# A change to a kernel

A Trainium2 kernel in raw Bass. Each change is traced through the code before it is run; then its result is given, and at the end why.

## The inputs

From the reference program:

~~~python
kernel_name = 'mk_conv_attn_hybrid_d4_conv_nchw256_r2_224a0c'
~~~

The reference program's inputs, by name, type and shape:

~~~text
x: float32 [4, 128, 32, 32]
L0_conv_theta_w: float32 [64, 128]
L0_conv_theta_b: float32 [64]
L0_conv_phi_w: float32 [64, 128]
L0_conv_phi_b: float32 [64]
L0_conv_g_w: float32 [64, 128]
L0_conv_g_b: float32 [64]
L0_conv_w_w: float32 [128, 64]
L0_conv_w_b: float32 [128]
L0_conv_gamma: float32 [128]
L0_conv_beta: float32 [128]
L1_conv_experts: float32 [8, 128, 128, 3, 3]
L1_conv_w_r1: float32 [128, 32]
L1_conv_b_r1: float32 [32]
L1_conv_w_r2: float32 [32, 8]
L1_conv_b_r2: float32 [8]
L1_conv_w_f1: float32 [16, 32]
L1_conv_b_f1: float32 [32]
L1_conv_w_f2: float32 [32, 1]
L1_conv_b_f2: float32 [1]
L2_attn_W_attn: float32 [128, 384]
L2_attn_W_proj: float32 [128, 128]
L2_ffn_attention_mask: float32 [8, 1, 1, 2048]
L2_ffn_wr: float32 [128, 1]
L2_ffn_br: float32 [1]
L2_ffn_w1: float32 [128, 512]
L2_ffn_b1: float32 [512]
L2_ffn_w2: float32 [512, 128]
L2_ffn_b2: float32 [128]
L3_attn_Wcq: float32 [128, 48]
L3_attn_q_norm_w: float32 [48]
L3_attn_Wq_nope: float32 [48, 512]
L3_attn_Wq_rope: float32 [48, 512]
L3_attn_Wckv: float32 [128, 32]
L3_attn_kv_norm_w: float32 [32]
L3_attn_Wk_nope: float32 [32, 512]
L3_attn_Wv: float32 [32, 512]
L3_attn_Wk_rope: float32 [128, 32]
L3_attn_W_imp: float32 [128, 1]
L3_attn_Wsel_k: float32 [128, 1024]
L3_attn_Wsel_v: float32 [128, 512]
L3_attn_Wwin_k: float32 [128, 1024]
L3_attn_Wwin_v: float32 [128, 512]
L3_attn_Wgate: float32 [128, 3]
L3_attn_Wproj: float32 [512, 128]
L3_ffn_gate_w: float32 [128, 8]
L3_ffn_gate_b: float32 [8]
L3_ffn_w1: float32 [8, 128, 512]
L3_ffn_b1: float32 [8, 512]
L3_ffn_w2: float32 [8, 512, 128]
L3_ffn_b2: float32 [8, 128]
~~~

## The kernel

This version passes the check below. Parts that the changes do not touch are left out, as marked.

~~~python
import itertools
import numpy as np
import concourse.bass as bass
from concourse import mybir
from contextlib import ExitStack
F32 = mybir.dt.float32
F32R = mybir.dt.float32r
BF16 = mybir.dt.bfloat16
U32 = mybir.dt.uint32
ALU = mybir.AluOpType
ACT = mybir.ActivationFunctionType
AX = mybir.AxisListType
B, C, HW, N = 4, 128, 32, 1024
# ... lines 14 to 484 left out
def norm_scalar(nc, act, s, b, P, XC, ln):
    act.wait_ge(s["ln_var"], b + 1)
    nc.scalar.activation(ln["sd"][:, :], ln["va"][:, :], ACT.Sqrt).then_inc(s["ln_std"], 1)
    for h in range(2):
        act.wait_ge(s["xt_ready"], b * 2 + h + 1)
        nc.scalar.activation(XC[:, h * HALF:(h + 1) * HALF], P[h], ACT.Copy).then_inc(s["xc_ready"], 1)
# ... lines 491 to 580 left out
        self.bank = {st: n % 3 for n, st in enumerate(jobs)}
# ... lines 582 to 590 left out
def stage_attn2(nc, keep, PS, P, T, ident, identb, masks, turned, d, rows_in):
    with ExitStack() as ctx:
# ... lines 593 to 596 left out
        XC = sb("XC", [C, N])
# ... lines 598 to 612 left out
        s = {n: keep.enter_context(nc.semaphore("a2_" + n)) for n in (*count, "ld", "ready", "stat", "inverse", "scaled",
# ... lines 614 to 631 left out
        with nc.Block() as block:
            @block.sync
            def _(sp):
                sp.dma_start(WA[:, :], d["W_attn"]).then_inc(s["ld"], 16)
                sp.dma_start(WP[:, :], d["W_proj2"]).then_inc(s["ld"], 16)
# ... lines 637 to 646 left out
                sp.wait_ge(s["ld"], 32)
                sp.wait_ge(rows_in, 32)
            @block.gpsimd
            def _(pool):
# ... lines 651 to 661 left out
                nc.gpsimd.memset(ones[:, :], 1.0).then_inc(s["ready"], 1)
                nc.gpsimd.memset(zero[:, :], 0.0).then_inc(s["ready"], 1)
                pool.wait_ge(s["ready"], 4)
# ... lines 665 to 670 left out
            def _(pe):
# ... lines 672 to 758 left out
                for st in course.steps:
# ... lines 760 to 762 left out
                    if st == ("qk", 0, 0, 0):
                        pe.wait_ge(s["scaled"], 1)
                        pe.wait_ge(s["ld"], 32)
                    elif st == ("turn", 0, 0):
                        pe.wait_ge(s["ready"], 4)
# ... lines 768 to 837 left out
            def _(dve):
# ... lines 839 to 901 left out
                nc.vector.memset(NM[:, :, :, :].bitcast(F32), 0.0).then_inc(s["ready"], 1)
                nc.vector.tensor_copy(identr[:, :], ident[:, :]).then_inc(s["ready"], 1)
                for st in course.steps:
# ... lines 905 to 907 left out
                    elif what == "xn":
                        normed_tokens(st[1])
                        if st[1] == 0:
                            dve.wait_ge(s["ld"], 32)
# ... lines 912 to 930 left out
RANK_STEPS = 5
# ... lines 932 to 935 left out
def rank_tensor_earlier(nc, pe, s, b, rk, bank):
    pe.wait_ge(s["beats"], b * NT + NT)
    for t in range(1, NT):
        for e in range(t):
            last = nc.tensor.matmul(bank[:, t:t + 1], rk["junk"][:, e, t * 128:(t + 1) * 128], rk["one"][:, :],
                                    start=(e == 0), stop=(e == t - 1))
    last.then_inc(s["beaten"], 1)
# ... lines 943 to 947 left out
def rank_vector(nc, dve, s, b, rk, below):
    row, col, cnt, junk = rk["row"], rk["col"], rk["cnt"], rk["junk"]
    dve.wait_ge(s["rk"], b * RANK_STEPS + 1)
# ... lines 951 to 957 left out
def rank_vector_end(nc, dve, s, b, rk, earlier):
    cnt = rk["cnt"]
    dve.wait_ge(s["rk"], b * RANK_STEPS + 2)
    nc.vector.tensor_tensor(rk["rank"][:, :], cnt[:, 0, :], cnt[:, 1, :], ALU.add).then_inc(s["rk"], 1)
    dve.wait_ge(s["rk"], b * RANK_STEPS + 3)
    dve.wait_ge(s["beaten"], b + 1)
    nc.vector.tensor_tensor(rk["rank"][:, 1:], rk["rank"][:, 1:], earlier[:, 1:NT], ALU.subtract).then_inc(s["rk"], 1)
    dve.wait_ge(s["rk"], b * RANK_STEPS + 4)
    nc.vector.tensor_tensor(rk["rank"][:, :], rk["rank"][:, :], rk["least"][:, :], ALU.is_lt).then_inc(s["rk"], 1)
    dve.wait_ge(s["rk"], b * RANK_STEPS + 5)
# ... lines 968 to 978 left out
def stage_ffn3(nc, keep, PS, P, T, ident, upto_tri, d, slots, out):
    with ExitStack() as ctx:
# ... lines 981 to 985 left out
        XC = sb("XC", [C, 2, N])
# ... lines 987 to 1009 left out
        names = ("ld", "stat", "var", "std", "inv", "normed", "beside", "xt_ready", "xc_ready", "one", "lg_ready", "shifted", "exp",
# ... lines 1011 to 1017 left out
        with nc.Block() as block:
            @block.sync
            def _(sp):
                for dst, src in ((gw[:, :], d["gate_w"]), (gb[:, :], d["gate_b"].broadcast_to([128, E3])),
# ... lines 1022 to 1024 left out
                    sp.dma_start(dst, src).then_inc(s["ld"], 16)
# ... lines 1026 to 1070 left out
            def _(pe):
# ... lines 1072 to 1129 left out
                pe.wait_ge(s["ld"], 96)
# ... lines 1131 to 1199 left out
            def _(dve):
# ... lines 1201 to 1297 left out
                dve.wait_ge(s["ld"], 96)
# ... lines 1299 to 1327 left out
SMALL = QR_ + KR_ + VD + 3
# ... lines 1329 to 1331 left out
def stage_middle(nc, keep, P, T, ident, lohi, below, tri, latents, d):
    with ExitStack() as ctx:
# ... lines 1334 to 1337 left out
        fln, frk = norm_tiles(sf), rank_tiles(sf)
        FXNs = [sf("XN%d" % i, [128, NT, C]) for i in range(2)]
        FXCs = [sf("XC%d" % i, [C, N]) for i in range(2)]
        wr, wrr, br = sf("wr", [C, 1]), sf("wrr", [C, 128]), sf("br", [128, 1])
        w1, b1 = sf("w1", [C, F]), sf("b1", [128, 4])
        w2, b2 = sf("w2", [128, 4, C]), sf("b2", [128, C])
        H, Y, gate = sf("H", [128, 4, N]), sf("Y", [128, NT, C]), sf("gate", [128, NT])
        f = {n: keep.enter_context(nc.semaphore("f2_" + n)) for n in NORM_SEMS + (
            "ld", "wrr_ready", "row_ready", "row_copied", *RANK_SEMS, "gated", "h_ready", "h_done", "y_ready", "y_scaled",
            "t_plus_x", "t_done")}
        jobs = [(m, half) for half in range(2) for m in range(4)]
        halves = [slice(0, HALF), slice(HALF, N)]
        ln, rk = norm_tiles(sb), rank_tiles(sb)
        XCs = [sb("XC%d" % i, [C, N]) for i in range(2)]
        CF, XS, row = sb("CF", [CKW + QR_, N]), sb("XS", [C, KEEP3]), rk["row"]
        CKS = sb("CKS", [128, N], F32R)
        XNs, SEL = [sb("XN%d" % i, [128, NT, C]) for i in range(2)], sb("SEL", [128, NT, KEEP3])
        SQ, CK = sb("SQ", [128, NT, QR_ + KR_]), sb("CK", [128, NT, CKW + QR_])
        SMs = [sb("SM%d" % i, [128, NT, SMALL]) for i in range(2)]
        CK2 = sb("CK2", [128, NT, 2, CKW])
        t1, t2 = sb("t1", [128, NT, VD]), sb("t2", [128, NT, VD])
        WS, wimp, wimpr = sb("WS", [C, SMALL]), sb("wimp", [C, 1]), sb("wimpr", [C, 128])
        ms = sb("ms", [128, 3, 2, NT])
        nw = sb("nw", [128, QR_ + KR_])
        gss = [sb("gs%d" % i, [128, 6, 3]) for i in range(2)]
        mean, ones = sb("mean", [128, 128]), sb("ones", [128, 128])
        iota, posn, cu = sb("iota", [128, KEEP3]), sb("posn", [128, NT]), sb("cu", [128, 2, NT + 8])
        cosT, sinT = sb("cosT", [128, NT, VD]), sb("sinT", [128, NT, VD])
        s = {n: keep.enter_context(nc.semaphore("l3_" + n)) for n in NORM_SEMS + (
            "ld", "ready", "sm_ready", "sm_copied", "row_ready", "row_copied", *RANK_SEMS, "sel", "selt_ready", "gsum", "gmean",
            "gsub", "gexp", "gate", "rms", "rms_std", "latent", "lt_ready", "lt_copied", "onehot", "xs_ready", "xs_copied",
            "ck_twice", "ckt_ready", "ckt_round", "ckt_split", "pos", "archived")}
        ARCHIVE = 16 * 5
        shared, rows, hidden = P[0:2], P[2:4], P[4:6]
        outs = (P[6], P[5])
        kept, earlier, earlier2 = P[7][:, 0:KEEP3], P[7][:, 256:256 + NT], P[7][:, 272:272 + NT]
        means, counts, totals = P[7][:, 288:291], P[7][:, 304:304 + NT], P[7][:, 304 + NT:304 + 2 * NT]
        with nc.Block() as block:
            @block.sync
            def _(sp):
                for dst, src in ((wr[:, :], d["wr"]), (br[:, :], d["br"].broadcast_to([128, 1])), (w1[:, :], d["w1"]),
                                 (b1[:, :], d["b1"]), (w2[:, :, :], d["w2"]), (b2[:, :], d["b2"].broadcast_to([128, C])),
                                 (frk["least"][:, :], d["least2"].broadcast_to([128, NT]))):
                    sp.dma_start(dst, src).then_inc(f["ld"], 16)
                for dst, src in ((WS[:, :], d["w_small"]), (wimp[:, :], d["w_imp"]), (nw[:, :], d["norm_w"].broadcast_to([128, 80])),
                                 (cosT[:, :, :], d["cos"]), (sinT[:, :, :], d["sin"]),
                                 (iota[:, :], d["iota"].broadcast_to([128, 256])),
                                 (rk["least"][:, :], d["least3"].broadcast_to([128, NT]))):
                    sp.dma_start(dst, src).then_inc(s["ld"], 16)
                for b in range(B):
                    entry, XC, gs = latents[b, :, :], XCs[b % 2], gss[b % 2]
                    sp.wait_ge(s["archived"], (b + 1) * ARCHIVE)
                    sp.wait_ge(s["xc_ready"], b * 2 + 2)
                    sp.wait_ge(s["ld"], 112)
                    sp.dma_start(entry[:, 0:N], XC[:, :]).then_inc(s["archived"], 16)
                    sp.wait_ge(s["lt_copied"], b * 2 + 2)
                    sp.dma_start(entry[0:CKW + QR_, N:2 * N], CF[:, :]).then_inc(s["archived"], 16)
                    sp.wait_ge(s["gate"], b * 5 + 5)
                    sp.dma_start(entry[:, 3 * N + KEEP3:3 * N + KEEP3 + 3], gs[:, 5, :]).then_inc(s["archived"], 16)
                    sp.wait_ge(s["ckt_split"], b * 2 + 2)
                    sp.dma_start(entry[:, 2 * N:3 * N], CKS[:, :].bitcast(F32)).then_inc(s["archived"], 16)
                    sp.wait_ge(s["xs_copied"], b + 1)
                    sp.dma_start(entry[:, 3 * N:3 * N + KEEP3], XS[:, :]).then_inc(s["archived"], 16)
                sp.wait_ge(s["archived"], (B + 1) * ARCHIVE)
            @block.gpsimd
            def _(pool):
                nc.gpsimd.memset(ones[:, :], 1.0).then_inc(s["ready"], 1)
                nc.gpsimd.memset(mean[:, :], 1.0 / N).then_inc(s["ready"], 1)
                nc.gpsimd.memset(cu[:, :, 0:8], 0.0).then_inc(s["ready"], 1)
                for b in range(B):
                    for g in range(2):
                        pool.wait_ge(f["ln_done"], b * 2 + g + 1)
                        t = T[:, bass.ds(b * NT + 4 * g, 4), :]
                        nc.gpsimd.tensor_tensor(t, t, FXNs[b % 2][:, 4 * g:4 * g + 4, :], ALU.add).then_inc(f["t_plus_x"], 1)
            @block.tensor
            def _(pe):
                def feed_rows(b):
                    pe.wait_ge(f["xc_ready"], b * 2 + 2)
                    if b:
                        pe.wait_ge(f["rk"], (b - 1) * RANK_STEPS + 1)
                    if b >= 2:
                        pe.wait_ge(s["rk"], (b - 2) * RANK_STEPS + 1)
                    for h in range(2):
# ... lines 1421 to 1427 stand in the diff
                        if k < 2 and b >= 2:
                            pe.wait_ge(s["ckt_split"], (b - 1) * 2)
                        if b or k >= 2:
# ... lines 1431 to 1436 stand in the diff
                            pe.wait_ge(f["h_done"], b * 8 + 8)
                        elif b:
                            pe.wait_ge(f["y_scaled"], b * 4 - 3)
                        for t in range(4):
                            for m in range(4):
                                k = (4 * g + t) * 128
                                last = nc.tensor.matmul(outs[g][:, t * 128:(t + 1) * 128], H[:, m, k:k + 128],
                                                        w2[:, m, :], start=(m == 0), stop=(m == 3))
                        last.then_inc(f["y_ready"], 1)
                def project(b):
                    XC = XCs[b % 2]
                    pe.wait_ge(s["xc_ready"], b * 2 + 2)
                    for half in range(2):
                        for t in range(4):
                            c = (4 * half + t) * 128
                            last = nc.tensor.matmul(shared[half][:, t * 128:t * 128 + SMALL], XC[:, c:c + 128], WS[:, :],
                                                    start=True, stop=True)
                        last.then_inc(s["sm_ready"], 1)
                    if b + 1 < B:
                        pe.wait_ge(f["rk"], (b + 1) * RANK_STEPS + 1)
                    else:
                        pe.wait_ge(s["rk"], (b - 1) * RANK_STEPS + 1)
                    for h in range(2):
                        nc.tensor.matmul(rows[h], wimpr[:, :], XC[:, halves[h]], start=True, stop=True).then_inc(s["row_ready"], 1)
                    pe.wait_ge(s["row_copied"], b * 2 + 2)
                    rank_tensor_columns(nc, pe, s, b, rk, rows, ident)
                def gate_means(b):
                    pe.wait_ge(s["gsum"], b + 1)
                    if b:
                        pe.wait_ge(s["pos"], (b - 1) * 3 + 1)
                    nc.tensor.matmul(means, mean[:, :], gss[b % 2][:, 0, :], start=True, stop=True).then_inc(s["gmean"], 1)
                def latent_rows(b):
                    pe.wait_ge(s["sm_copied"], b * 2 + 2)
                    if b + 2 < B:
                        pe.wait_ge(f["xc_ready"], (b + 2) * 2 + 2)
                    pe.wait_ge(s["latent"], b + 1)
                    for half in range(2):
                        for t in range(4):
                            last = nc.tensor.transpose(shared[half][0:CKW + QR_, t * 128:(t + 1) * 128],
                                                       CK[:, 4 * half + t, :], ident[:, :])
                        last.then_inc(s["lt_ready"], 1)
                    pe.wait_ge(s["ck_twice"], b + 1)
                    if b + 1 < B:
                        pe.wait_ge(f["h_done"], (b + 1) * 8 + 8)
                        pe.wait_ge(f["y_scaled"], (b + 1) * 4 + 2)
                    else:
                        pe.wait_ge(s["ckt_split"], b * 2)
                    for half in range(2):
                        for t in range(4):
                            last = nc.tensor.transpose(hidden[half][:, t * 128:(t + 1) * 128],
                                                       CK2[:, 4 * half + t, :, :].rearrange("p r c -> p (r c)"), ident[:, :])
                        last.then_inc(s["ckt_ready"], 1)
                def selected(b):
                    if b:
                        pe.wait_ge(s["xs_copied"], b)
                    rank_tensor_earlier(nc, pe, s, b, rk, earlier2)
# ... lines 1493 to 1498 stand in the diff
                    last.then_inc(s["xs_ready"], 1)
                norm_tensor(nc, pe, f, 0, shared, FXNs[0], ident)
# ... lines 1501 to 1509 stand in the diff
                    if i:
# ... lines 1511 to 1520 stand in the diff
                        if i:
                            pe.wait_ge(s["sm_copied"], i * 2)
                        norm_tensor(nc, pe, f, i + 1, shared, FXNs[(i + 1) % 2], ident)
                    if i:
                        gate_means(i - 1)
# ... lines 1526 to 1532 stand in the diff
                def feed_rows(b):
                    if b:
                        act.wait_ge(f["rk"], (b - 1) * RANK_STEPS + 2)
                    for h in range(2):
                        act.wait_ge(f["row_ready"], b * 2 + h + 1)
                        nc.scalar.activation(frk["row"][:, halves[h]], rows[h], ACT.Identity, bias=br[:, 0:1]).then_inc(f["row_copied"], 1)
                def feed(b):
                    for k, (m, half) in enumerate(jobs):
                        act.wait_ge(f["h_ready"], b * 8 + k + 1)
                        nc.scalar.activation(H[:, m, halves[half]], hidden[k % 2], ACT.Gelu_apprx_tanh, bias=b1[:, m:m + 1])\
                            .then_inc(f["h_done"], 1)
                def projected(b):
                    for half in range(2):
                        act.wait_ge(s["sm_ready"], b * 2 + half + 1)
                        nc.scalar.activation(SMs[b % 2][:, 4 * half:4 * half + 4, :],
                                             shared[half].rearrange("p (t c) -> p t c", t=4)[:, :, 0:SMALL], ACT.Copy)\
                            .then_inc(s["sm_copied"], 1)
                    if b:
                        act.wait_ge(s["rk"], (b - 1) * RANK_STEPS + 2)
                    for h in range(2):
                        act.wait_ge(s["row_ready"], b * 2 + h + 1)
                        nc.scalar.activation(row[:, halves[h]], rows[h], ACT.Copy).then_inc(s["row_copied"], 1)
                def latent_rows(b):
                    act.wait_ge(s["rms"], b * 5 + 4)
                    nc.scalar.activation(ms[:, 1, :, :], ms[:, 0, :, :], ACT.Sqrt).then_inc(s["rms_std"], 1)
                    act.wait_ge(s["archived"], (b + 1) * ARCHIVE)
                    act.wait_ge(s["latent"], b + 1)
                    nc.scalar.activation(CK2[:, :, :, :], CK[:, :, None, 0:CKW].broadcast_to([128, NT, 2, CKW]), ACT.Copy)\
                        .then_inc(s["ck_twice"], 1)
                    for half in range(2):
                        act.wait_ge(s["lt_ready"], b * 2 + half + 1)
                        nc.scalar.activation(CF[:, halves[half]], shared[half][0:CKW + QR_, :], ACT.Copy).then_inc(s["lt_copied"], 1)
# ... lines 1565 to 1576 stand in the diff
                    if i + 1 < B:
                        norm_scalar(nc, act, f, i + 1, shared, FXCs[(i + 1) % 2], fln)
                    if i:
                        latent_rows(i - 1)
                    if i + 1 < B:
                        feed_rows(i + 1)
# ... lines 1583 to 1588 stand in the diff
            def _(dve):
                def feed(b):
                    rank_vector_end(nc, dve, f, b, frk, earlier)
                    nc.vector.tensor_tensor(gate[:, :], frk["rank"][:, :], frk["col"][:, :], ALU.mult).then_inc(f["gated"], 1)
                    dve.wait_ge(f["gated"], b + 1)
                    for g in range(2):
                        dve.wait_ge(f["y_ready"], b * 2 + g + 1)
                        nc.vector.tensor_tensor(Y[:, 4 * g:4 * g + 4, :], outs[g].rearrange("p (t c) -> p t c", t=4),
                                                b2[:, None, :].broadcast_to([128, 4, C]), ALU.add).then_inc(f["y_scaled"], 1)
                    for g in range(2):
                        y = Y[:, 4 * g:4 * g + 4, :]
                        dve.wait_ge(f["y_scaled"], b * 4 + g + 1)
                        nc.vector.tensor_tensor(y, y, gate[:, 4 * g:4 * g + 4, None].broadcast_to([128, 4, C]), ALU.mult)\
                            .then_inc(f["y_scaled"], 1)
                    dve.wait_ge(f["t_plus_x"], b * 2 + 2)
                    for g in range(2):
                        dve.wait_ge(f["y_scaled"], b * 4 + g + 3)
                        t = T[:, bass.ds(b * NT + 4 * g, 4), :]
                        nc.vector.tensor_tensor(t, t, Y[:, 4 * g:4 * g + 4, :], ALU.add).then_inc(f["t_done"], 1)
                def feed_norm(b):
                    if b >= 2:
                        dve.wait_ge(f["t_plus_x"], (b - 1) * 2)
                    norm_vector(nc, dve, f, b, T, FXNs[b % 2], fln)
                def small(b):
                    SM, gs = SMs[b % 2], gss[b % 2]
                    dve.wait_ge(s["sm_copied"], b * 2 + 2)
                    nc.vector.tensor_reduce(gs[:, 0, :], SM[:, :, SMALL - 3:].rearrange("p t c -> p c t"), AX.X, ALU.add)\
                        .then_inc(s["gsum"], 1)
                    nc.vector.tensor_tensor(SQ[:, :, :], SM[:, :, 0:QR_ + KR_], SM[:, :, 0:QR_ + KR_], ALU.mult).then_inc(s["rms"], 1)
                    dve.wait_ge(s["rms"], b * 5 + 1)
                    nc.vector.tensor_reduce(ms[:, 2, 0, :], SQ[:, :, 0:QR_], AX.X, ALU.add).then_inc(s["rms"], 1)
                    nc.vector.tensor_reduce(ms[:, 2, 1, :], SQ[:, :, QR_:], AX.X, ALU.add).then_inc(s["rms"], 1)
                    dve.wait_ge(s["rms"], b * 5 + 3)
                    nc.vector.tensor_scalar(ms[:, 0, 0, :], ms[:, 2, 0, :], 1.0 / QR_, 1e-6, ALU.mult, ALU.add)
                    nc.vector.tensor_scalar(ms[:, 0, 1, :], ms[:, 2, 1, :], 1.0 / KR_, 1e-6, ALU.mult, ALU.add).then_inc(s["rms"], 1)
                    kr = SM[:, :, QR_ + KR_:QR_ + KR_ + VD]
                    nc.vector.tensor_tensor(t1[:, :, :], kr, cosT[:, :, :], ALU.mult)
                    nc.vector.tensor_tensor(t2[:, :, 0:16], kr[:, :, 16:], sinT[:, :, 0:16], ALU.mult)
                    nc.vector.tensor_tensor(t2[:, :, 16:], kr[:, :, 0:16], sinT[:, :, 16:], ALU.mult)
                    rank_vector_columns(nc, dve, s, b, rk, rows)
                def latent(b):
                    SM, gs = SMs[b % 2], gss[b % 2]
                    dve.wait_ge(s["rms_std"], b + 1)
                    nc.vector.reciprocal(ms[:, 2, :, :], ms[:, 1, :, :]).then_inc(s["rms"], 1)
                    dve.wait_ge(s["rms"], b * 5 + 5)
                    nc.vector.tensor_tensor(t1[:, :, :], t1[:, :, :], t2[:, :, :], ALU.add)
                    nc.vector.tensor_tensor(CK[:, :, KR_ + VD:], SM[:, :, 0:QR_],
                                            ms[:, 2, 0, :, None].broadcast_to([128, NT, QR_]), ALU.mult)
                    nc.vector.tensor_tensor(CK[:, :, 0:KR_], SM[:, :, QR_:QR_ + KR_],
                                            ms[:, 2, 1, :, None].broadcast_to([128, NT, KR_]), ALU.mult).then_inc(s["gate"], 1)
                    dve.wait_ge(s["gate"], b * 5 + 1)
                    nc.vector.tensor_scalar(CK[:, :, KR_:KR_ + VD], t1[:, :, :], 1.0 / H3, None, ALU.mult)
                    nc.vector.tensor_tensor(CK[:, :, KR_ + VD:], CK[:, :, KR_ + VD:],
                                            nw[:, None, 0:QR_].broadcast_to([128, NT, QR_]), ALU.mult)
                    nc.vector.tensor_tensor(CK[:, :, 0:KR_], CK[:, :, 0:KR_],
                                            nw[:, None, QR_:].broadcast_to([128, NT, KR_]), ALU.mult).then_inc(s["latent"], 1)
                    dve.wait_ge(s["gmean"], b + 1)
                    nc.vector.tensor_reduce(gs[:, 1, 0:1], means, AX.X, ALU.max).then_inc(s["gate"], 1)
                    dve.wait_ge(s["gate"], b * 5 + 2)
                    nc.vector.tensor_scalar(gs[:, 2, :], means, gs[:, 1, 0:1], None, ALU.subtract).then_inc(s["gsub"], 1)
                def selected(b):
                    gs = gss[b % 2]
                    for half in range(2):
                        dve.wait_ge(s["ckt_round"], b * 2 + half + 1)
                        cks = CKS[:, halves[half]]
                        nc.vector.scalar_tensor_tensor(out=cks, in0=cks.bitcast(F32), scalar=lohi[:, 0:1], in1=hidden[half],
                                                       op0=ALU.mult, op1=ALU.add).then_inc(s["ckt_split"], 1)
                    dve.wait_ge(s["gexp"], b + 1)
                    nc.vector.tensor_reduce(gs[:, 4, 0:1], gs[:, 3, :], AX.X, ALU.add).then_inc(s["gate"], 1)
                    dve.wait_ge(s["gate"], b * 5 + 3)
                    nc.vector.reciprocal(gs[:, 4, 1:2], gs[:, 4, 0:1]).then_inc(s["gate"], 1)
                    dve.wait_ge(s["gate"], b * 5 + 4)
                    dve.wait_ge(s["archived"], (b + 1) * ARCHIVE)
                    nc.vector.tensor_scalar(gs[:, 5, :], gs[:, 3, :], gs[:, 4, 1:2], None, ALU.mult).then_inc(s["gate"], 1)
                    rank_vector_end(nc, dve, s, b, rk, earlier2)
                    dve.wait_ge(s["selt_ready"], b + 1)
                    nc.vector.tensor_copy(cu[:, 0, 8:], totals).then_inc(s["sel"], 1)
                    for k, sh in enumerate((1, 2, 4)):
                        dve.wait_ge(s["sel"], b * 4 + 1 + k)
                        nc.vector.tensor_tensor(cu[:, (k + 1) % 2, 8:], cu[:, k % 2, 8:], cu[:, k % 2, 8 - sh:8 + NT - sh], ALU.add)\
                            .then_inc(s["sel"], 1)
                    dve.wait_ge(s["sel"], b * 4 + 4)
                    nc.vector.tensor_tensor(posn[:, :], counts, cu[:, 1, 7:7 + NT], ALU.add).then_inc(s["pos"], 1)
                    dve.wait_ge(s["pos"], b * 3 + 1)
                    nc.vector.tensor_tensor(posn[:, :], posn[:, :], rk["rank"][:, :], ALU.mult).then_inc(s["pos"], 1)
# ... lines 1674 to 1679 stand in the diff
                nc.vector.memset(rk["one"][:, :], 1.0).then_inc(s["archived"], ARCHIVE)
                nc.vector.memset(frk["one"][:, :], 1.0)
# ... lines 1682 to 1699 stand in the diff
                    if 0 < i and i + 1 < B:
                        feed_norm(i + 1)
                    if i:
                        small(i - 1)
                        latent(i - 1)
                        rank_vector(nc, dve, s, i - 1, rk, below)
                        selected(i - 1)
ROOM = 6 * 1024
ZS = 6
ROWS = 3 * QUAD
REACH = 64
GROUPS = ("s", "w0", "w1", "q0", "w2", "q1", "w3", "q2", "q3")
FINAL = B * NQ - 1
class Count:
    def __init__(self, events, credit=0):
        ahead = [key for key, early in events if early]
        self.at = {key: n for n, (key, _) in enumerate(events)}
        self.early = {key: n for n, key in enumerate(ahead)}
        self.total, self.credit, self.base = len(events), credit, credit + len(ahead)
        owned = [n for n, (_, early) in enumerate(events) if not early]
        self.last_owned = max(owned) if owned else -1
        self.alone = {events[n][0]: at for at, n in enumerate(owned)}
        assert len(self.at) == len(events)
    def now(self, key, q):
        if q is None:
            return self.credit + self.early[key] + 1 if key in self.early else None
        if isinstance(q, int):
            return self.base + self.alone[key] + 1
        return self.base + self.at[key] + 1
    def past(self, key, q):
        if q is None:
            return None
        assert key not in self.early or self.at[key] >= self.last_owned, key
        value = self.base + self.at[key] + 1 - self.total
        assert value >= 1, key
        return value
def attention_tiles():
    halves, per, tiles = range(N // HALF), HALF // 128, []
    for p in halves:
        own = [(2, (per * p + i) * 128, i * 128, min(128 + REACH, HALF - i * 128), 0) for i in range(per)]
        tiles.append(own[0::2] + ([(2, (per * p - 1) * 128, 0, REACH, 1)] if p else []) + own[1::2])
        tiles.append([(1, 0, 0, HALF, None), (1, 128, 0, HALF, None)])
    for p in halves:
        tiles.append([(0, j * 128, 0, HALF, None) for j in range(per * p)] +
                     [(0, (per * p + i) * 128, i * 128, HALF - i * 128, 2) for i in range(per)])
    return tiles
ORDER = """
wk tr.q2 tr.q3 split.tr.q2 split.tr.q3
score.4.0
score.4.1 v.v1.0 near.4.0
score.4.2
score.4.3
score.5.0 +load.next near.4.1 near.4.2 near.4.3
score.5.1 near.5.0
score.5.2
score.5.3 near.5.1 near.5.2 v.v1.1 near.5.3 near.6.0 value.4.4 near.6.1 near.6.2 near.6.3 turn.0.2 near.7.0 value.5.5 add.7 near.7.1 near.7.2 k1.0 near.7.3
score.6.0 split.k1.0 k1.1 sum.1 norm.1 turn.0.3 k1.2 split.k1.1 split.k1.2
score.6.1 k1.3 split.k1.3
score.7.0
score.7.1
score.8.0 far.0.0 value.6.6 value.7.7 value.8.8 far.1.0 far.1.1
score.9.0 far.2.0 far.2.1 far.2.2 turn.1.0 far.2.3
score.9.1 far.3.0 far.3.1 ysum.1 far.3.2
score.10.0 far.3.3
score.11.0 far.4.0 far.4.1
score.11.1
score.11.2 far.4.2 far.4.3
score.11.3 double.k0 far.4.4 far.5.0 +load.own far.5.1 value.9.9 value.10.10 value.11.11 add.8 far.5.2 far.5.3 add.9 add.10 add.11 add.12 add.13 add.14 add.15
score.12.0 far.5.4 turn.1.1 far.5.5 join.4 far.6.0
score.12.1 far.6.1
score.12.2
score.12.3 far.6.2 far.6.3
score.13.0
score.13.1 far.6.4 far.6.5 join.5 sum.2 norm.2 +a.s
score.13.2
score.13.3 +rot.s far.6.6 far.6.7 value.12.12 add.16 sum.3 norm.3 value.13.13 +a.w0 +rot.w0 join.6 far.7.0
score.14.0 far.7.1
score.14.1
score.14.2
score.14.3
# ... lines 1780 to 1908 left out
        self.bank = {key: n % 3 for n, (key, _) in enumerate(self.jobs)}
# ... lines 1910 to 1930 left out
def stage_heads(nc, keep, PS, P, T, ident, identb, masks, turned, latents, d, slots, emptied):
    with ExitStack() as ctx:
# ... lines 1933 to 1950 left out
        XC, CF, XS = sb("XC", [C, N]), sb("CF", [CKW + QR_, N]), sb("XS", [C, KEEP3])
# ... lines 1952 to 1967 left out
        s = {n: keep.enter_context(nc.semaphore("a3_" + n)) for n in (*plan.sem, "ready", "ld", "projection", "rows")}
# ... lines 1969 to 1997 left out
        with nc.Block() as block:
            @block.sync
            def _(sp):
                def load(name, g, b, q, at):
                    entry = latents[bass.ds(b, 1), :, :].rearrange("b p n -> (b p) n")
                    if name == "next":
                        if q is not None:
                            after(sp, q, at, ("filled", plan.jobs[-1][0]))
                            sp.wait_ge(s["ready"], 7)
# ... lines 2007 to 2012 left out
                    else:
                        after(sp, q, at, ("copied", ("v", "v1", 1)), ("copied", ("k1", 3)))
                        sp.wait_ge(s["ready"], 7)
# ... lines 2016 to 2040 left out
                sp.dma_start(angles[:, :, :, :], d["angles"]).then_inc(s["ld"], 16)
# ... lines 2042 to 2052 left out
            def _(pool):
# ... lines 2054 to 2091 left out
                nc.gpsimd.memset(ones[:, :], 1.0).then_inc(s["ready"], 1)
                nc.gpsimd.memset(zero[:, :], 0.0).then_inc(s["ready"], 1)
# ... lines 2094 to 2101 left out
            def _(pe):
# ... lines 2103 to 2279 left out
                pe.wait_ge(s["ready"], 7)
# ... lines 2281 to 2360 left out
            def _(dve):
# ... lines 2362 to 2458 left out
                nc.vector.memset(WQ[0:CKW, :], 0.0).then_inc(s["ready"], 1)
                nc.vector.memset(WKL[:, :, :].bitcast(F32), 0.0).then_inc(s["ready"], 1)
                nc.vector.memset(WV[:, :], 0.0).then_inc(s["ready"], 1)
                nc.vector.memset(NM[:, :, :].bitcast(F32), 0.0).then_inc(s["ready"], 1)
                for n, name in enumerate(name for name in plan.sem if plan.sem[name][1].credit):
                    nc.vector.memset(MX[:, n // 8, n // 4 % 2, n % 4:n % 4 + 1], 0.0).then_inc(s[name], plan.sem[name][1].credit)
                nc.vector.tensor_copy(identr[:, :], ident[:, :]).then_inc(s["ready"], 1)
                dve.wait_ge(s["ld"], 16)
                dve.wait_ge(s["ready"], 7)
# ... lines 2468 to 2475 left out
        PS = ctx.enter_context(nc.psum_tensor("PS", [128, 8, HALF], F32))
# ... lines 2477 to 2480 left out
        identb, both = sb("identb", [128, 128], BF16), sb("masks", [128, 7, 128], BF16)
# ... lines 2482 to 2577 left out
~~~

## The check

Each version is built for the chip and then run in the instruction-level simulator with its race detector on. The run must end, and the outputs must be finite and agree with the reference within bounds. A version can fail by a data race, a semaphore race, a deadlock, NaN or inf, wrong values, a read of memory that it has not written, or a refusal by the build. The simulator fills memory that was never written with NaN and refuses most reads of bytes that still belong to an earlier tile.

## Change 1, to the kernel above

~~~diff
--- before.py
+++ after.py
@@ -1421,7 +1421,7 @@
                         nc.tensor.matmul(rows[h], wrr[:, :], FXCs[b % 2][:, halves[h]], start=True, stop=True).then_inc(f["row_ready"], 1)
                     pe.wait_ge(f["row_copied"], b * 2 + 2)
                     rank_tensor_columns(nc, pe, f, b, frk, rows, ident)
-                def feed(b):
+                def feed_hidden(b):
                     for k, (m, half) in enumerate(jobs):
                         if k < 2 and b:
                             pe.wait_ge(f["y_scaled"], b * 4 - 2)
@@ -1431,6 +1431,7 @@
                             pe.wait_ge(f["h_done"], b * 8 + k - 1)
                         nc.tensor.matmul(hidden[k % 2], w1[:, m * 128:(m + 1) * 128], FXCs[b % 2][:, halves[half]],
                                          start=True, stop=True).then_inc(f["h_ready"], 1)
+                def feed_out(b):
                     for g in range(2):
                         pe.wait_ge(f["h_done"], b * 8 + 4 * g + 4)
                         if g == 1:
@@ -1493,6 +1494,8 @@
                     pe.wait_ge(s["rk"], b * RANK_STEPS + 5)
                     nc.tensor.matmul(counts, tri[:, :], rk["rank"][:, :], start=True, stop=True)
                     nc.tensor.matmul(totals, ones[:, :], rk["rank"][:, :], start=True, stop=True).then_inc(s["selt_ready"], 1)
+                    if b + 2 < B:
+                        feed_hidden(b + 2)
                     pe.wait_ge(s["onehot"], b + 1)
                     for t in range(NT):
                         last = nc.tensor.matmul(kept, XNs[b % 2][:, t, :], SEL[:, t, :], start=(t == 0), stop=(t == NT - 1))
@@ -1501,9 +1504,15 @@
                 pe.wait_ge(f["ld"], 112)
                 pe.wait_ge(f["wrr_ready"], 1)
                 feed_rows(0)
+                feed_hidden(0)
                 for i in range(B + 1):
                     if i < B:
-                        feed(i)
+                        feed_out(i)
+                        if i:
+                            pe.wait_ge(f["rk"], (i - 1) * RANK_STEPS + 4)
+                        if i >= 2:
+                            pe.wait_ge(s["xs_copied"], i - 1)
+                        rank_tensor_earlier(nc, pe, f, i, frk, earlier)
                     if i == 1:
                         pe.wait_ge(s["ready"], 4)
                         pe.wait_ge(s["ld"], 112)
@@ -1511,10 +1520,6 @@
                         if i >= 2:
                             pe.wait_ge(s["lt_copied"], (i - 1) * 2)
                         norm_tensor(nc, pe, s, i - 1, shared, XNs[(i - 1) % 2], ident)
-                    if i < B:
-                        if i:
-                            pe.wait_ge(f["rk"], (i - 1) * RANK_STEPS + 4)
-                        rank_tensor_earlier(nc, pe, f, i, frk, earlier)
                     if i:
                         project(i - 1)
                     if i + 1 < B:
@@ -1526,7 +1531,9 @@
                         latent_rows(i - 1)
                     if i + 1 < B:
                         feed_rows(i + 1)
-                    if i:
+                    if i == 0:
+                        feed_hidden(1)
+                    else:
                         selected(i - 1)
             @block.scalar
             def _(act):
@@ -1565,12 +1572,11 @@
                     for half in range(2):
                         act.wait_ge(s["ckt_ready"], b * 2 + half + 1)
                         nc.scalar.activation(CKS[:, halves[half]], hidden[half], ACT.Copy).then_inc(s["ckt_round"], 1)
+                norm_scalar(nc, act, f, 0, shared, FXCs[0], fln)
                 act.wait_ge(f["ld"], 112)
-                norm_scalar(nc, act, f, 0, shared, FXCs[0], fln)
                 feed_rows(0)
+                feed(0)
                 for i in range(B + 1):
-                    if i < B:
-                        feed(i)
                     if i:
                         norm_scalar(nc, act, s, i - 1, shared, XCs[(i - 1) % 2], ln)
                         projected(i - 1)
@@ -1583,6 +1589,9 @@
                     if i:
                         act.wait_ge(s["gsub"], i)
                         nc.scalar.activation(gss[(i - 1) % 2][:, 3, :], gss[(i - 1) % 2][:, 2, :], ACT.Exp).then_inc(s["gexp"], 1)
+                    if i + 1 < B:
+                        feed(i + 1)
+                    if i:
                         act.wait_ge(s["xs_ready"], i)
                         nc.scalar.activation(XS[:, :], kept, ACT.Copy).then_inc(s["xs_copied"], 1)
             @block.vector
@@ -1674,6 +1683,8 @@
                     dve.wait_ge(s["pos"], b * 3 + 2)
                     nc.vector.tensor_scalar(posn[:, :], posn[:, :], -1.0, None, ALU.add).then_inc(s["pos"], 1)
                     dve.wait_ge(s["pos"], b * 3 + 3)
+                    if b:
+                        dve.wait_ge(s["xs_ready"], b)
                     for t in range(NT):
                         ins = nc.vector.tensor_scalar(SEL[:, t, :], iota[:, :], posn[:, t:t + 1], None, ALU.is_equal)
                     ins.then_inc(s["onehot"], 1)
@@ -1682,18 +1693,18 @@
                 feed_norm(0)
                 dve.wait_ge(f["ld"], 112)
                 nc.vector.tensor_copy(wrr[:, :], wr[:, 0:1].broadcast_to([C, 128])).then_inc(f["wrr_ready"], 1)
-                dve.wait_ge(s["ld"], 112)
-                nc.vector.tensor_copy(wimpr[:, :], wimp[:, 0:1].broadcast_to([C, 128])).then_inc(s["ready"], 1)
                 for i in range(B + 1):
                     if i < B:
                         rank_vector_columns(nc, dve, f, i, frk, rows)
                         rank_vector(nc, dve, f, i, frk, below)
                     if i == 0:
                         feed_norm(1)
+                        dve.wait_ge(s["ld"], 112)
+                        nc.vector.tensor_copy(wimpr[:, :], wimp[:, 0:1].broadcast_to([C, 128])).then_inc(s["ready"], 1)
                     else:
                         dve.wait_ge(f["t_done"], i * 2)
-                        if i >= 2:
-                            dve.wait_ge(s["xs_ready"], i - 1)
+                        if i >= 3:
+                            dve.wait_ge(s["xs_ready"], i - 2)
                         norm_vector(nc, dve, s, i - 1, T, XNs[(i - 1) % 2], ln)
                     if i < B:
                         feed(i)
~~~

### Trace

1. Hunks in diff order.
   - PE `feed` splits into `feed_hidden` (writes `hidden` = P[4], P[5]; increments `h_ready`) and `feed_out` (reads `H`, writes `outs` = P[6], P[5]; increments `y_ready`).
   - PE `selected(b)` gains `feed_hidden(b + 2)` between `totals` and the `onehot` wait.
   - PE prologue gains `feed_hidden(0)`. The loop head runs `feed_out(i)` and then the f-side `rank_tensor_earlier` (P[7]), with a new `xs_copied` wait.
   - The old place of that rank call is removed.
   - At i = 0 PE runs `feed_hidden(1)`, otherwise `selected(i-1)`.
   - ACT: `norm_scalar(f, 0)` moves ahead of the `ld` wait, and `feed(0)` moves out of the loop.
   - ACT: `feed(i+1)` sits between the Exp and the `XS` copy.
   - DVE `selected(b)` gains `wait_ge(s["xs_ready"], b)` before `SEL`.
   - DVE: the `s["ld"]` wait and `wimpr` copy move into i = 0. The wait before `norm_vector(s)` relaxes from `xs_ready` i-1 to i-2.

2. Trip counts, B = 4. PE calls `feed_hidden` as 0 (prologue), 1 (i = 0), 2 (`selected(0)`, i = 1), 3 (`selected(1)`, i = 2). ACT calls `feed` as 0, then 1, 2, 3 at i = 0, 1, 2. `feed_out` and DVE `feed` run at i = 0..3. `h_ready` and `h_done` therefore meet in the same order on both sides, ending at 32.

3. Does the early hidden layer overwrite `H` while `feed_out(i)` still reads it? `feed_hidden(i+1)` at k < 2 has `pe.wait_ge(f["y_scaled"], b * 4 - 2)`. For b = 1 that is 2, for b = 2 it is 6, for b = 3 it is 10. Those values are the two bias additions of DVE `feed(i)`, each after `y_ready`. Both output groups are then complete, and ACT writes `H` only after `h_ready`. The same wait frees P[5], shared by `outs[1]` and `hidden[1]`.

4. Do `hidden` and the CK transposes collide in P[4], P[5]? At i = 1, `latent_rows(0)` waits `h_done` 16 and `y_scaled` 6, so the Gelu reads of batch 1 and the reads of `outs` are over. After it, `feed_hidden(2)` waits `ckt_split` (2-1)*2 = 2, which DVE gives after both `scalar_tensor_tensor` reads of `hidden`. Those in turn follow `ckt_round`, so ACT's copies are over as well. At i = 2, b = 3 waits 4. At i = 4, `latent_rows(3)` waits `ckt_split` 6, while `feed(3)` was already covered at i = 3 by `h_done` 32 and `y_scaled` 14. The banks change hands behind a wait every time.

5. `feed_out(b)`: g = 0 waits `h_done` 8b+4, covering half 0 because `jobs` puts `half` outermost. For b > 0 it also waits `y_scaled` 4b-3 for P[6]. g = 1 waits 8b+8, so all Gelu reads of P[5] precede its matmuls. Between `feed_hidden(b)` and `feed_out(b)` PE issues only the tail of `selected`, namely `kept` in P[7]. No intruder.

6. `FXCs`: `feed_hidden(b)` follows `feed_rows(b)`, which waits `xc_ready` 2b+2. The buffer is rewritten by `norm_scalar(f, b+2)` at i = b+1, behind `xt_ready` from PE transposes issued after `feed_out(b)`, which required `h_done` for batch b. The hidden matmuls have ended by then.

7. Bank P[7] holds `kept`, both `earlier` areas, `means`, `counts` and `totals`, and the Trainium skill's PSUM page makes two engines on one bank and quadrant a collision even at disjoint columns. Can the moved `rank_tensor_earlier(f, i)` meet a reader?
   - ACT copy of `kept` from `selected(i-2)`: `pe.wait_ge(s["xs_copied"], i - 1)`, with 1 at i = 2 and 2 at i = 3. At i = 1 no `kept` exists yet.
   - DVE subtract of the previous `earlier`: `f["rk"]` (i-1)*5+4 is exactly that instruction's increment.
   - DVE reads of `totals` and `counts` in `selected(i-2)`: they precede `onehot`, which PE has already waited on.

8. Later writers of P[7] in the same trip: `gate_means(i-1)` waits `gsum` i, incremented by `small(i-1)`, after DVE's `feed(i)` has waited past its `earlier` subtract. At i = 4 there is no f-side rank call. There `gsum` 4 depends on `sm_copied` 8, given by ACT `projected(3)`, which follows the `XS` copy of batch 2 on ACT's strict FIFO. `selected(3)` also waits `xs_copied` 3. During ACT's copy of `kept`, DVE could read P[7] only after `beaten` or `gmean`, and PE gives those after the copy. No bank clash.

9. Accumulation in P[7]: `feed_hidden(b+2)` falls after `totals` stops and before `kept` starts, and writes only P[4], P[5]. No group is open across it, so no `start` clears another group's bits.

10. Relaxed DVE wait. `norm_vector(s, i-1)` writes `XNs[(i-1)%2]`, last read for `kept` in `selected(i-3)`. That increments `xs_ready` to i-2, the value now awaited for i >= 3. At i = 2, `XNs[1]` is new. What else did the stronger wait protect? `SEL` is single, and `dve.wait_ge(s["xs_ready"], b)` now covers it: b = 1 waits 1, b = 3 waits 3. `rk["rank"]` is read by `counts` and `totals`, whose `selt_ready` DVE awaits. `gss` and `SMs` alternate, and `gs` row 5 has its `archived` wait.

11. Does the ACT reordering deadlock? At i = 1 ACT reaches `feed(2)` after Exp, needing `gsub` 1 from `latent(0)`, whose `gmean` PE gave before `latent_rows(0)`. PE reaches `feed_hidden(2)` after `selt_ready` 1, which needs `rank_vector_end` on DVE. DVE there needs `ckt_round`, `gexp`, `archived` and `beaten`, none of which waits for `feed(2)`: ACT issues CK copies and Exp first. PE then waits `y_scaled` 6 and `ckt_split` 2, both already passed in DVE order. ACT's `xs_ready` follows the hidden jobs on both sides. At i = 0, DVE reaches `feed(0)` after rank work and `feed_norm(1)`, and PE supplies `y_ready` and `beaten` at the loop head. No cycle.

12. Does placing rank before `norm_tensor(s, i-1)` form one? `beats` come from `rank_vector(f, i)`, first on DVE in trip i. Its columns come from PE `feed_rows(i)` in the previous trip. `xs_copied` i-1 comes at the end of ACT's previous trip. All precede.

13. Moved loads. `norm_scalar` uses `sd`, `va`, `XC` and PSUM only, and `br` and `b1` are read after `f["ld"]` 112. `wimpr` is written at DVE i = 0, while PE reads it at i >= 1 after `s["ready"]` 4 (three pool memsets plus this copy). `nw`, `cosT` and `iota` are first read at i = 1, after the moved `s["ld"]` wait. The bodies of `rank_vector_columns` and `norm_tensor` are left out and unchanged.

14. Weighing: no access is left without an order and no wait is short. The riskiest new access is the earlier f-side rank write into P[7] beside ACT's read of `kept`, closed by `pe.wait_ge(s["xs_copied"], i - 1)`. Next is `feed_hidden` into the shared `hidden` banks, closed by the `y_scaled` and `ckt_split` waits. The arithmetic is unchanged, so the forecast is a pass.

Verdict before the run: it passes the check (chance of passing: 88 in 100).

### Result

The version passed the check. It also gave the right result on a Trainium2 chip.

## Why change 1 passed

A near version failed with a data race:

~~~text
PsumBankConflict: PSUM bank conflict (core 0): PE WRITE(PS) and the earlier Activation READ(PS) both use PSUM bank 7, partitions 0-31, and nothing orders them: the earlier instruction is Activation instruction #307 and engine PE is only synchronized with Activation instructions through #306.
Prior Instruction I-5616 : ACT Activation wait:S[l3_xs_ready]>=1 out=[dt.float32@l3_XS_set:[[256, 128], [1, 256]]] in=[dt.float32@PS_set+3584:[[4096, 128], [1, 256]], 0, 1, 0] func=ActivationFunctionType.Copy  update:S[l3_xs_copied]++1
[cut]
~~~

From that version to this one:

~~~diff
--- before.py
+++ after.py
@@ -1511,4 +1511,6 @@
                         if i:
                             pe.wait_ge(f["rk"], (i - 1) * RANK_STEPS + 4)
+                        if i >= 2:
+                            pe.wait_ge(s["xs_copied"], i - 1)
                         rank_tensor_earlier(nc, pe, f, i, frk, earlier)
                     if i == 1:
~~~

The easiest place to break is bank 7. `P[7]` holds `kept` and `earlier`, and `rank_tensor_earlier(nc, pe, f, i, frk, earlier)` now runs right after `feed_out(i)`. On ACT, `feed(i + 1)` now stands before the copy `nc.scalar.activation(XS[:, :], kept, ACT.Copy)`.

In the kernel before the change, ACT ran `feed(i)` at the head of the next trip, after that copy. PE's `h_done` waits in its own `feed(i)` therefore also covered the copy. Now `feed_out(2)` waits `h_done` 24, which ACT reaches before copying batch 0's `kept`.

The added `pe.wait_ge(s["xs_copied"], i - 1)` restores the order: 1 at i = 2, 2 at i = 3.

The near version lacks only that wait. Its message names the ACT copy into `l3_XS_set`, waiting `l3_xs_ready` >= 1, as #307, with PE synchronized only through #306. #306 is likely the last Gelu of `feed(2)`, and the PE write, cut from the message, is likely the `earlier` matmul at i = 2.

The deciding rule is in the message and in the PSUM skill page: two engines may not use one bank and quadrant unordered, even at disjoint columns.

The trace in hindsight. The forecast was right. Step 7 decided it: it asked whether the moved rank matmuls meet ACT's read of `kept` and closed that with the `xs_copied` wait, the very line that the near version lacks. Its values recount to 1 at i = 2 and 2 at i = 3. It did not say that `h_done` gave this order before the change.



Step 12 rests partly on the left-out body of `rank_vector` for `beats`, and step 13 leaves other bodies unseen. The pass settles, for the simulator, the deadlock questions of steps 11 and 12 and the orders in steps 3 to 10; the separate chip run gave the right result.

To carry over. When a change moves work ahead of a PSUM evacuation on one engine's queue, check whether another engine's wait on that work had also been covering the evacuation. If it had, look for a wait on the evacuation itself before the next write to any column of that bank.
